# A change to a kernel

A Trainium2 kernel in raw Bass. Each change is traced through the code before it is run; then its result is given, and at the end why.

## The inputs

From the reference program:

~~~python
kernel_name = 'mk_lm_tower_d2_tok_ids256_r4_82a087'
~~~

The reference program's inputs, by name, type and shape:

~~~text
x: int32 [16, 128]
L0_tok_W: float32 [50257, 64]
L0_attn_Wq: float32 [64, 64]
L0_attn_Wk: float32 [64, 64]
L0_attn_Wv: float32 [64, 64]
L0_ffn_gamma: float32 [64]
L0_ffn_beta: float32 [64]
L0_ffn_Wr: float32 [64, 8]
L0_ffn_br: float32 [8]
L0_ffn_W1: float32 [8, 64, 128]
L0_ffn_b1: float32 [8, 128]
L0_ffn_W2: float32 [8, 128, 64]
L0_ffn_b2: float32 [8, 64]
L1_attn_Wq: float32 [64, 64]
L1_attn_bq: float32 [64]
L1_attn_Wk: float32 [64, 64]
L1_attn_bk: float32 [64]
L1_attn_Wv: float32 [64, 64]
L1_attn_bv: float32 [64]
L1_attn_Wg: float32 [64, 192]
L1_attn_bg: float32 [192]
L1_attn_input_bias: float32 [64]
L1_attn_norm_scale: float32 [64]
L1_ffn_route_id: int32 [64]
L1_ffn_Wi: float32 [128, 64]
L1_ffn_bi: float32 [128]
L1_ffn_Wr: float32 [2, 16, 128, 128]
L1_ffn_br: float32 [2, 16, 128]
L1_ffn_Ws: float32 [2, 1, 128, 128]
L1_ffn_bs: float32 [2, 1, 128]
L1_ffn_Wo: float32 [64, 128]
L1_ffn_bo: float32 [64]
~~~

## The kernel

This version passes the check below. Parts that the changes do not touch are left out, as marked.

~~~python
from contextlib import ExitStack
import numpy as np
import concourse.bass as bass
from concourse import mybir
P = 128
B = 16
D = 64
HALVES = 2
Q = 4
BQ = B // Q
PQ = BQ // HALVES
C = BQ * D
E = 8
HID = 128
NE1 = 16
L1 = 2
GROUPS = 64
GT = B * P // GROUPS
GQ = GROUPS // Q
PARTS = 3
LEVELS = 7
EPS = 1e-5
SCALE = D ** -0.5
MASKED = 1e10
ALU = mybir.AluOpType
ACT = mybir.ActivationFunctionType
# ... lines 27 to 29 left out
AX = mybir.AxisListType
C_ID = 0
C_CAUSAL = C_ID + P
C_SUM = C_CAUSAL + P
C_MASK = C_SUM + LEVELS * P
C_TIE = C_MASK + (LEVELS + 1) * P
C_RANK = C_TIE + E * E
C_POS = C_RANK + E
C_HALF = C_POS + D
C_POW = C_HALF + HALVES
C_ROW = C_POW + BQ
N_CONST = C_ROW + 1
(M_V0, M_F, M_I, M_Q, M_K, M_V, M_O) = range(7)
NM = 7
(K_GAMMA, K_BETA, K_BGI, K_IB, K_BGF, K_BQ, K_BK) = range(7)
NK = 7
R_BR = 0
R_NS = R_BR + E
R_BO = R_NS + D
R_BV = R_BO + D
R_BG = R_BV + D
NR = R_BG + D
W_W2 = 0
W_WO = W_W2 + E * D
W_B1 = W_WO + D
W_BI = W_B1 + E
NW = W_BI + 1
# ... lines 57 to 91 left out
def tower(nc, table, tokens, route, consts_d, pick_d, wqk_d, diag_d, wr_d, first_d, cols_d, rows_d, hid_d, b2_d,
          routed_d, shared_d, bias_d, shared_bias_d, out):
    with ExitStack() as ctx:
        def sb(name, shape, dt=F32):
            return ctx.enter_context(nc.sbuf_tensor(name, shape, dt))
        def sem(name):
            return ctx.enter_context(nc.semaphore(name))
        psum = ctx.enter_context(nc.psum_tensor("psum", [P, 8, 512], F32))
        turned_w = psum[:, 1, :].bitcast(BF16)
        consts = sb("consts", [P, N_CONST])
# ... lines 102 to 127 left out
        mv = sb("mv", [P, 4, B, 2])
# ... lines 129 to 132 left out
        xT = norm[:, 1, :]
# ... lines 134 to 142 left out
        logit = sb("logit", [P, 2, BQ, E])
        ge = work[:, 3, 0:2 * BQ * E * E].rearrange("p (a b e j) -> p a b e j", a=2, b=BQ, e=E)
        sel = sb("sel", [P, 2, BQ, E])
        back = sb("back", [P, 2, BQ, E])
# ... lines 147 to 158 left out
        sp = work[:, 3, :]
# ... lines 160 to 169 left out
        G = work[:, 0:4, :].rearrange("p (a n) (m c) -> p a (n m) c", a=2, c=C)
# ... lines 171 to 180 left out
        outs = kT
        tok_in = sem("tok_in")
        consts_in = sem("consts_in")
        small_in = sem("small_in")
        diag_in = sem("diag_in")
        first_in = sem("first_in")
        hid_in = sem("hid_in")
        route_in = sem("route_in")
        slots_in = sem("slots_in")
        embed_in = [sem(f"embed_in{q}") for q in range(Q)]
        out_done = sem("out_done")
        zeroed = sem("zeroed")
        score_w_ps = sem("score_w_ps")
        score_w_ok = sem("score_w_ok")
        setup_ok = sem("setup_ok")
        ln_stats = sem("ln_stats")
        ln_rstd = sem("ln_rstd")
        ln_out = sem("ln_out")
        xT_ps = sem("xT_ps")
        xT_ok = sem("xT_ok")
        z_ps = sem("z_ps")
        z_ok = sem("z_ok")
        pick_in = sem("pick_in")
# ... lines 204 to 262 left out
        a_order = sem("a_order")
        def qs(q):
            return slice(q * C, (q + 1) * C)
        def per_seq(ap, n=BQ, k=D):
            return ap.unsqueeze(2).to_broadcast([P, n, k])
        def repeated(ap, n, k):
            return ap.unsqueeze(1).to_broadcast([P, n, k])
        block = ctx.enter_context(nc.Block())
        @block.sync
        def _(sp):
            sp.dma_start(tok_sb[:, :], tokens).then_inc(tok_in, 16)
            sp.dma_start(wqk[:, :, :], wqk_d).then_inc(small_in, 16)
            sp.dma_start(consts[:, :], consts_d).then_inc(consts_in, 16)
            sp.dma_start(rows[:, :], rows_d.partition_broadcast(P)).then_inc(small_in, 16)
            sp.wait_ge(zeroed, 4)
            for n in range(HALVES):
                part = slice(n * D, (n + 1) * D)
                sp.dma_start(diag[part, :, part], diag_d).then_inc(diag_in, 16)
                sp.dma_start(router_w[part, n * E:(n + 1) * E], wr_d).then_inc(diag_in, 16)
                sp.dma_start(cols[part, :], cols_d).then_inc(diag_in, 16)
                sp.dma_start(first[part, :, :], first_d).then_inc(first_in, 16)
            sp.dma_start(hidw[:, :], hid_d).then_inc(hid_in, 16)
            sp.dma_start(pick[:, :, :].rearrange("p e m -> p (e m)"), pick_d).then_inc(pick_in, 16)
            for n in range(BQ):
                sp.dma_start(b2[n * E:(n + 1) * E, n * D:(n + 1) * D], b2_d).then_inc(pick_in, 16)
            sp.dma_start(route_sb[:, :], route.partition_broadcast(P)).then_inc(route_in, 16)
            sp.dma_start(shared[:, :], shared_d).then_inc(slots_in, 16)
            sp.dma_start(routed[:, :], routed_d).then_inc(slots_in, 16)
            for n in range(PARTS):
                sp.dma_start(bias_rows[32 * n:32 * n + NE1, :], bias_d).then_inc(bias_in, 16)
            sp.dma_start(bias_sh[:, :], shared_bias_d.partition_broadcast(P)).then_inc(bias_in, 16)
            for q in range(Q):
                sp.wait_ge(out_ok, q + 1)
                sp.dma_start(out[q * BQ:(q + 1) * BQ].rearrange("b t d -> t b d"),
                             outs[:, qs(q)].rearrange("p (b d) -> p b d", b=BQ)).then_inc(out_done, 16)
            sp.wait_ge(out_done, 16 * Q)
        @block.gpsimd
        def _(gp):
            def power(n, q, scale, shift, src, wait, done):
                seqs = slice(q * BQ, (q + 1) * BQ)
                gp.wait_ge(*wait)
                nc.gpsimd.tensor_scalar(var[:, n, seqs], src, scale, shift, ALU.mult, ALU.add).then_inc(g_order, 1)
                count[0] += 1
                gp.wait_ge(g_order, count[0])
                nc.gpsimd.tensor_tensor(rstd[:, n, seqs], var[:, n, seqs], consts[:, C_POW:C_POW + BQ],
                                        ALU.pow).then_inc(done, 1)
            count = [0]
            def norm_power(n, q):
                scale, shift = (1.0 + EPS, EPS * EPS) if n == 1 else (1.0, EPS)
                power(n, q, scale, shift, mv[:, n, q * BQ:(q + 1) * BQ, 1], (ln_stats, n * Q + q + 1), ln_rstd)
            gp.wait_ge(tok_in, 16)
            gp.wait_ge(consts_in, 16)
            for q in range(Q):
                for b in range(q * BQ, (q + 1) * BQ):
                    nc.gpsimd.indirect_dma_start(
                        out=h[:, b * D:(b + 1) * D], out_offset=None, in_=table,
                        in_offset=bass.IndirectOffsetOnAxis(ap=tok_sb[:, b:b + 1], axis=0),
                    ).then_inc(embed_in[q], 16)
                if q >= 1:
                    norm_power(0, q - 1)
            norm_power(0, Q - 1)
            for q in range(Q):
                norm_power(1, q)
            gp.wait_ge(slots_in, 32)
            gp.wait_ge(route_in, 16)
            for n in range(L1):
                nc.gpsimd.tensor_tensor(shared[:, n * HID:(n + 1) * HID], shared[:, n * HID:(n + 1) * HID],
                                        ident, ALU.add).then_inc(g_order, 1)
            count[0] += L1
            gp.wait_ge(g_order, count[0])
            W = L1 * HID
            def merge(q):
                slots = (slots_a, slots_b)[q // 2]
                if q >= 2:
                    gp.wait_ge(u_ps, 4 * (q + 1))
                with gp.Fori(0, GQ) as g:
                    expert = gp.value_load(route_sb[0:1, bass.ds(g + q * GQ, 1)], min_val=0, max_val=NE1 - 1)
                    nc.gpsimd.tensor_tensor(slots[:, bass.ds(g * W + q % 2 * GQ * W, W)],
                                            routed[:, bass.ds(expert * W, W)], shared[:, :],
                                            ALU.add).then_inc(slot_ok, 1)
            merge(0)
            merge(1)
            for q in range(Q):
                norm_power(2, q)
            def mask_levels(q):
                gp.wait_ge(score_ok, q + 1)
                if q >= 2:
                    gp.wait_ge(u_ps, 4 * (q - 1))
                for n in range(3, LEVELS + 1):
                    mask = consts[:, C_MASK + n * P:C_MASK + (n + 1) * P]
                    last = nc.gpsimd.tensor_tensor(
                        level_s[:, q % 2, n, :].rearrange("p (b t) -> p b t", b=BQ),
                        score[:, q % 2, :].rearrange("p (b t) -> p b t", b=BQ),
                        repeated(mask, BQ, P), ALU.mult)
                last.then_inc(level_s_ok, 1)
            def rms_power(q):
                power(4, q, 1.0 / D, 1e-8, var[:, 3, q * BQ:(q + 1) * BQ], (ms_ok, q + 1), rms_ok)
            mask_levels(0)
            for i in range(Q):
                if i + 1 < Q:
                    mask_levels(i + 1)
# ... lines 364 to 372 left out
        @block.scalar
        def _(act):
            def copy_xT(n, q):
                act.wait_ge(xT_ps, n * Q + q + 1)
                src = psum[:, q % 2, 0:C]
                if n == 3:
                    copy_apart(src, q, lambda o, i, part: nc.scalar.activation(o, i, ACT.Copy), xT_ok)
                elif n == 1:
                    def affine(o, i, part):
                        return nc.scalar.activation(o, i, ACT.Identity, bias=cols[part, K_BETA:K_BETA + 1],
                                                    scale=cols[part, K_GAMMA:K_GAMMA + 1])
                    affine(xT[:, qs(q)], src, slice(0, P))
                    copy_apart(src, q, affine, xT_ok)
                else:
                    nc.scalar.activation(xT[:, qs(q)], src, ACT.Copy).then_inc(xT_ok, 1)
            def copy_apart(src, q, copy, done):
                for n in range(HALVES):
                    part = slice(n * D, (n + 1) * D)
                    last = copy(apart[part, q, n, :], src[part], part)
                last.then_inc(done, 1)
            def copy_z(q):
                act.wait_ge(z_ps, q + 1)
                copy_apart(psum[:, 2, 0:C], q, lambda o, i, part: nc.scalar.activation(o, i, ACT.Copy), z_ok)
            def softmax_exp(q):
                act.wait_ge(s_bias, q + 1)
                if q >= 2:
                    act.wait_ge(av_ps, q - 1)
                for j in range(BQ):
                    k = q * BQ + j
                    last = nc.scalar.activation(prob[:, q % 2, j, :], sc[:, q % 2, j, :], ACT.Exp,
                                                bias=nbias[:, k:k + 1], scale=SCALE,
                                                accum_out=psums[:, k:k + 1])
                last.then_inc(prob_ok, 1)
            act.wait_ge(diag_in, 16 * 6)
            act.wait_ge(zeroed, 5)
            for i in range(Q + 2):
                if i < Q:
                    copy_xT(0, i)
                if 0 <= i - 1 < Q:
                    copy_z(i - 1)
                if 0 <= i - 2 < Q:
                    softmax_exp(i - 2)
            copy_xT(1, 0)
            def router_tanh(q):
                act.wait_ge(logit_off, q + 1)
                nc.scalar.activation(off[:, q % 2, :, :], off[:, q % 2, :, :], ACT.Tanh).then_inc(tanh_ok, 1)
            def copy_wT(q):
                act.wait_ge(wT_ps, q + 1)
                if q >= 2:
                    act.wait_ge(spread_ps, E * (q - 1))
                    act.wait_ge(y_ps, q - 1)
                nc.scalar.activation(wT_b[0:PARTS * E, q % 2, :], turned_w[0:PARTS * E, 0:512], ACT.Copy)
                nc.scalar.activation(wT_f[0:BQ * E, q % 2, :], psum[0:BQ * E, 1, C:C + P], ACT.Copy).then_inc(wT_ok, 1)
            def gelu(k):
                act.wait_ge(up_ps, k + 1)
                if k >= 4:
                    act.wait_ge(down_ps, k - 3)
                nc.scalar.activation(hid[:, k % 4, :], psum[:, 3 + k % 2, :], ACT.Gelu,
                                     bias=hidw[:, W_B1 + k % E:W_B1 + k % E + 1]).then_inc(up_ok, 1)
            def copy_yT(q):
                act.wait_ge(down_ps, E * (q + 1))
                if q >= 2:
                    act.wait_ge(y_ps, q - 1)
                nc.scalar.activation(yT[:, q % 2, :], psum[:, 7, 0:C], ACT.Copy).then_inc(yT_ok, 1)
            act.wait_ge(hid_in, 16)
            act.wait_ge(zeroed, 6)
            router_tanh(0)
            copy_wT(0)
            for k in range(Q * E):
                q, e = k // E, k % E
                gelu(k)
                if e == 0 and q + 1 < Q:
                    copy_xT(1, q + 1)
                if e == 2 and q >= 1:
                    copy_yT(q - 1)
                if e == 4 and q + 1 < Q:
                    router_tanh(q + 1)
                if e == 7 and q + 1 < Q:
                    copy_wT(q + 1)
            copy_yT(Q - 1)
            act.wait_ge(setup_ok, 1)
            def gates(q):
                act.wait_ge(gates_ps, q + 1)
                nc.scalar.activation(li[:, qs(q)], psum[:, 2 + q % 2 * 3, 0:C], ACT.Tanh, bias=cols2[:, 0:1],
                                     scale=0.1)
                nc.scalar.activation(sp[:, qs(q)], psum[:, 2 + q % 2 * 3, C:2 * C], ACT.Relu,
                                     bias=cols[:, K_BGF:K_BGF + 1])
                nc.scalar.activation(fs[:, qs(q)], psum[:, 2 + q % 2 * 3, C:2 * C], ACT.Abs,
                                     bias=cols[:, K_BGF:K_BGF + 1])
                nc.scalar.activation(kT[:, qs(q)], psum[:, 3 + q % 2 * 3, 0:C], ACT.Identity, bias=cols2[:, 2:3],
                                     scale=SCALE).then_inc(gates_read, 1)
            def copy_score(q):
                act.wait_ge(score_ps, q + 1)
# ... lines 466 to 490 left out
            def decays(q):
                act.wait_ge(expo_ok, q + 1)
                nc.scalar.activation(fs[:, qs(q)], phi[:, qs(q)], ACT.Exp)
                nc.scalar.activation(li[:, qs(q)], li[:, qs(q)], ACT.Exp).then_inc(decay_ok, 1)
# ... lines 495 to 545 left out
        @block.tensor
        def _(pe):
            def transpose_x(n, q):
                k = n * Q + q
                pe.wait_ge(ln_out, k + 1)
                if k >= 2:
                    pe.wait_ge(xT_ok, k - 1)
                for b in range(PQ):
                    last = nc.tensor.transpose(psum[:, q % 2, b * P:(b + 1) * P],
                                               xn[:, q * C + b * P:q * C + (b + 1) * P], ident)
                last.then_inc(xT_ps, 1)
            pe.wait_ge(consts_in, 16)
            pe.wait_ge(small_in, 32)
            for n in range(HALVES):
                last = nc.tensor.matmul(psum[n * D:(n + 1) * D, 7, 0:D], wqk[:, 0, :], wqk[:, 1, :],
                                        start=True, stop=True)
            last.then_inc(score_w_ps, 1)
            def project(q):
                pe.wait_ge(xT_ok, q + 1)
                if q >= 1:
                    pe.wait_ge(z_ok, q)
                nc.tensor.matmul(psum[:, 2, 0:C], score_w[:, :], xT[:, qs(q)], start=True, stop=True).then_inc(z_ps, 1)
            def scores(q):
                pe.wait_ge(z_ok, q + 1)
                if q >= 2:
                    pe.wait_ge(s_masked, q - 1)
                for b in range(PQ):
                    last = nc.tensor.matmul(psum[:, 5 + q % 2, b * 2 * P:(b + 1) * 2 * P],
                                            xT[:, q * C + b * P:q * C + (b + 1) * P],
                                            apart[:, q, :, b * P:(b + 1) * P], start=True, stop=True)
                last.then_inc(s_ps, 1)
                if q >= 2:
                    pe.wait_ge(vs_ok, q - 1)
                for b in range(PQ):
                    last = nc.tensor.matmul(psum[:, 3 + q % 2, b * P:(b + 1) * P],
                                            xT[:, q * C + b * P:q * C + (b + 1) * P], diag[:, M_V0, :],
                                            start=True, stop=True)
                last.then_inc(v_ps, 1)
            def attend(q):
                pe.wait_ge(prob_ok, q + 1)
                pe.wait_ge(vs_ok, q + 1)
                if q >= 1:
                    pe.wait_ge(av_added, q)
                for b in range(PQ):
                    for n in range(HALVES):
                        at = slice(b * P + n * D, b * P + (n + 1) * D)
                        last = nc.tensor.matmul(psum[:, 7, at], prob[:, q % 2, b * HALVES + n, :],
                                                vs[:, q % 2, at], start=True, stop=True)
                last.then_inc(av_ps, 1)
            pe.wait_ge(score_w_ok, 2)
            pe.wait_ge(diag_in, 16 * 6)
            for i in range(Q + 3):
                if i < Q:
                    transpose_x(0, i)
                if 0 <= i - 1 < Q:
                    project(i - 1)
                if 0 <= i - 2 < Q:
                    scores(i - 2)
                if 0 <= i - 3 < Q:
                    attend(i - 3)
            def router(q):
                pe.wait_ge(xT_ok, Q + q + 1)
                if q == 0:
                    pe.wait_ge(xT_ok, Q)
                else:
                    pe.wait_ge(wT_ok, q)
                for b in range(PQ):
                    last = nc.tensor.matmul(psum[:, 1, b * HALVES * E:(b + 1) * HALVES * E],
                                            xT[:, q * C + b * P:q * C + (b + 1) * P], router_w[:, :],
                                            start=True, stop=True)
                last.then_inc(logit_ps, 1)
            def turn_weights(q):
                pe.wait_ge(weights_ok, q + 1)
                for b in range(PQ):
                    for n in range(HALVES):
                        at = (n * PQ + b) * P
                        nc.tensor.transpose(turned_w[0:PARTS * E, at:at + P],
                                            wsplit[:, q % 2, b * HALVES + n, :, :].rearrange("p a e -> p (a e)"),
                                            ident_b)
                nc.tensor.transpose(psum[0:BQ * E, 1, C:C + P],
                                    wfull[:, q % 2, :, :].rearrange("p b e -> p (b e)"), ident).then_inc(wT_ps, 1)
            def up(k):
                if k == 0:
                    pe.wait_ge(first_in, 32)
                    pe.wait_ge(vs_ok, Q)
                if k >= 2:
                    pe.wait_ge(up_ok, k - 1)
                nc.tensor.matmul(psum[:, 3 + k % 2, :], first[:, k % E, :],
                                 apart[:, k // E, :, :].rearrange("p h c -> p (h c)"),
                                 start=True, stop=True).then_inc(up_ps, 1)
            def spread(k):
                if k == 0:
                    pe.wait_ge(s_masked, Q)
                if k % E == 0:
                    pe.wait_ge(wT_ok, k // E + 1)
                if k >= 2:
                    pe.wait_ge(weigh_ok, k - 1)
                nc.tensor.matmul(psum[:, 5 + k % 2, :], pick[:, k % E, :], wT_b[:, k // E % 2, :],
                                 start=True, stop=True).then_inc(spread_ps, 1)
            def down(k):
                pe.wait_ge(weigh_ok, k + 1)
                if k == 0:
                    pe.wait_ge(av_added, Q)
                    pe.wait_ge(hid_in, 16)
                elif k % E == 0:
                    pe.wait_ge(yT_ok, k // E)
                e = k % E
                for n in range(HALVES):
                    last = nc.tensor.matmul(psum[n * D:(n + 1) * D, 7, 0:C],
                                            hidw[:, W_W2 + e * D:W_W2 + (e + 1) * D],
                                            hid[:, k % 4, n * C:(n + 1) * C], start=e == 0, stop=e == E - 1)
                last.then_inc(down_ps, 1)
            def experts_out(q):
                pe.wait_ge(yT_ok, q + 1)
                if q >= 1:
                    pe.wait_ge(y_added, q)
                nc.tensor.matmul(psum[:, 2, 0:C], wT_f[:, q % 2, :], b2[:, :], start=True, stop=False,
                                 skip_group_check=True)
                for b in range(PQ):
                    last = nc.tensor.matmul(psum[:, 2, b * P:(b + 1) * P], yT[:, q % 2, b * P:(b + 1) * P], ident,
                                            start=False, stop=b == PQ - 1, skip_group_check=True)
                last.then_inc(y_ps, 1)
            pe.wait_ge(pick_in, 16 * (1 + BQ))
            transpose_x(1, 0)
            router(0)
            turn_weights(0)
            pe.wait_ge(z_ok, Q)
            for k in range(Q * E + 2):
                q, e = k // E, k % E
                if k < Q * E:
                    up(k)
                    spread(k)
                if k >= 2:
                    down(k - 2)
# ... lines 680 to 682 left out
                    router(q + 1)
                if e == 3 and q >= 1:
                    experts_out(q - 1)
                if e == 6 and q + 1 < Q:
                    turn_weights(q + 1)
            experts_out(Q - 1)
            def gates(q):
                pe.wait_ge(xT_ok, 2 * Q + q + 1)
                if q == 0:
                    pe.wait_ge(y_added, Q)
                    pe.wait_ge(up_ok, Q * E)
                    pe.wait_ge(weigh_ok, Q * E)
                    pe.wait_ge(yT_ok, Q)
                if q >= 2:
                    pe.wait_ge(gates_read, q - 1)
                for k, (bank, at) in zip((M_I, M_F, M_K), ((2, 0), (2, C), (3, 0))):
                    nc.tensor.matmul(psum[:, bank + q % 2 * 3, at:at + C], diag[:, k, :], xT[:, qs(q)],
                                     start=True, stop=True)
                if q >= 1:
                    pe.wait_ge(q_ok, q)
                last = nc.tensor.matmul(psum[:, 4, 0:C], diag[:, M_Q, :], xT[:, qs(q)], start=True, stop=True)
                last.then_inc(gates_ps, 1)
                if q >= 1:
                    pe.wait_ge(vo_ok, q)
                for b in range(PQ):
                    last = nc.tensor.matmul(psum[:, 7, b * 2 * P:(b + 1) * 2 * P],
                                            xT[:, q * C + b * P:q * C + (b + 1) * P],
                                            diag[:, M_V:M_O + 1, :].rearrange("p m c -> p (m c)"),
                                            start=True, stop=True)
                last.then_inc(vo_ps, 1)
            def score(q):
                pe.wait_ge(gates_read, q + 1)
                pe.wait_ge(q_ok, q + 1)
                if q < 2:
                    pe.wait_ge(gates_read, Q)
                else:
                    pe.wait_ge(score_ok, q - 1)
                for b in range(PQ):
                    last = nc.tensor.matmul(psum[:, 5 + q % 2, b * 2 * P:(b + 1) * 2 * P],
                                            kT[:, q * C + b * P:q * C + (b + 1) * P],
                                            apart[:, q, :, b * P:(b + 1) * P], start=True, stop=True)
                last.then_inc(score_ps, 1)
# ... lines 725 to 756 left out
            def arguments(q, n):
                k = 4 * q + n
                if q == 0 and n == 0:
                    pe.wait_ge(decay_t, Q)
                    pe.wait_ge(xT_ok, 3 * Q)
                if k >= 2:
                    pe.wait_ge(G_ok, k - 1)
                for j in range(min(2, LEVELS - 2 * n)):
                    at = C_SUM + (2 * n + j) * P
                    last = nc.tensor.matmul(psum[:, k % 2, j * C:(j + 1) * C], consts[:, at:at + P],
                                            phi_t[:, q, :], start=True, stop=True)
                last.then_inc(arg_ps, 1)
# ... lines 769 to 793 left out
                if i < 2:
                    score(i + 2)
            def feed_first(q):
                pe.wait_ge(xT_ok, 3 * Q + q + 1)
                if q == 0:
                    pe.wait_ge(u_read, 4 * Q)
                else:
                    pe.wait_ge(f0_ok, q)
                nc.tensor.matmul(psum[:, 2, :], first[:, E, :], apart[:, q, :, :].rearrange("p h c -> p (h c)"),
                                 start=True, stop=True).then_inc(f0_ps, 1)
# ... lines 804 to 866 left out
        def _(dve):
            count = [0]
            def link(ins):
                count[0] += 1
                ins.then_inc(v_order, 1)
                dve.wait_ge(v_order, count[0])
# ... lines 873 to 895 left out
            def feed_biases():
                dve.wait_ge(route_in, 16)
                link(nc.vector.tensor_copy(route_f[:, :], route_sb[:, :]))
                nc.vector.tensor_scalar(one_hot[:, :].rearrange("p (g t) -> p g t", g=GROUPS),
                                        per_seq(route_f[:, :], GROUPS, GT), consts[:, C_ROW:C_ROW + 1], None,
                                        ALU.is_equal).then_inc(hot_ok, 1)
                dve.wait_ge(bias_in, 16 * (PARTS + 1))
                link(nc.vector.tensor_tensor(bias_rows[:, :], bias_rows[:, :], bias_sh[:, :], ALU.add))
                for n, spans in enumerate((((0, P),), ((32, 64), (64, P)), ((64, P),))):
                    for lo, hi in spans:
                        if n > 0:
                            link(nc.vector.tensor_tensor(bias_rows[lo:hi, :], bias_rows[lo:hi, :],
                                                         bias_b[lo:hi, :], ALU.subtract))
                        link(nc.vector.tensor_copy(bias_b[lo:hi, :], bias_rows[lo:hi, :]))
                nc.vector.memset(route_f[:, 0:1], 0.0).then_inc(hot_ok, 1)
            def stats(n, q):
                for b in range(q * BQ, (q + 1) * BQ):
                    last = nc.vector.bn_stats(bn[:, b, :], h[:, b * D:(b + 1) * D])
                link(last)
                for b in range(q * BQ, (q + 1) * BQ):
                    last = nc.vector.bn_aggr(mv[:, n, b, :], bn[:, b, :])
                last.then_inc(ln_stats, 1)
            def normalise(n, q):
                dve.wait_ge(ln_rstd, n * Q + q + 1)
                for b in range(q * BQ, (q + 1) * BQ):
                    last = nc.vector.tensor_scalar(xn[:, b * D:(b + 1) * D], h[:, b * D:(b + 1) * D],
                                                   mv[:, n, b, 0:1], rstd[:, n, b:b + 1], ALU.subtract, ALU.mult)
                last.then_inc(ln_out, 1)
            def embed(q):
                dve.wait_ge(embed_in[q], 16 * BQ)
                link(nc.vector.tensor_tensor(h[:, qs(q)].rearrange("p (b d) -> p b d", b=BQ),
                                             h[:, qs(q)].rearrange("p (b d) -> p b d", b=BQ),
                                             repeated(consts[:, C_POS:C_POS + D], BQ, D), ALU.add))
                stats(0, q)
            def softmax_bias(q):
                dve.wait_ge(s_ps, q + 1)
                if q >= 2:
                    dve.wait_ge(prob_ok, q - 1)
                nc.vector.tensor_tensor(sc[:, q % 2, :, :],
                                        psum[:, 5 + q % 2, :].rearrange("p (b t) -> p b t", b=BQ),
                                        repeated(consts[:, C_CAUSAL:C_CAUSAL + P], BQ, P),
                                        ALU.subtract).then_inc(s_masked, 1)
                dve.wait_ge(s_masked, q + 1)
                seqs = slice(q * BQ, (q + 1) * BQ)
                link(nc.vector.tensor_reduce(nmax[:, seqs], sc[:, q % 2, :, :], AX.X, ALU.max, negate=True))
                nc.vector.tensor_scalar(nbias[:, seqs], nmax[:, seqs], SCALE, None, ALU.mult).then_inc(s_bias, 1)
            def scale_v(q):
                seqs = slice(q * BQ, (q + 1) * BQ)
                dve.wait_ge(prob_ok, q + 1)
                link(nc.vector.reciprocal(rsum[:, seqs], psums[:, seqs]))
                dve.wait_ge(v_ps, q + 1)
                if q >= 2:
                    dve.wait_ge(av_ps, q - 1)
                nc.vector.tensor_tensor(vs[:, q % 2, :].rearrange("p (b d) -> p b d", b=BQ),
                                        psum[:, 3 + q % 2, 0:C].rearrange("p (b d) -> p b d", b=BQ),
                                        per_seq(rsum[:, seqs]), ALU.mult).then_inc(vs_ok, 1)
            def add_attention(q):
                dve.wait_ge(av_ps, q + 1)
                nc.vector.tensor_tensor(h[:, qs(q)], psum[:, 7, 0:C], h[:, qs(q)], ALU.add).then_inc(av_added, 1)
                dve.wait_ge(av_added, q + 1)
                stats(1, q)
            dve.wait_ge(consts_in, 16)
            for i in range(Q + 4):
                if i < Q:
                    embed(i)
                if 0 <= i - 1 < Q:
                    normalise(0, i - 1)
                if 0 <= i - 3 < Q:
                    softmax_bias(i - 3)
                if 0 <= i - 4 < Q:
                    scale_v(i - 4)
                    add_attention(i - 4)
                if 0 <= i - 5 < Q:
                    normalise(1, i - 5)
            normalise(1, Q - 1)
            def choose(q):
                a = q % 2
                lg, cmp, se, bk = logit[:, a], ge[:, a], sel[:, a], back[:, a]
                dve.wait_ge(logit_ps, q + 1)
                link(nc.vector.tensor_tensor(lg, psum[:, 1, 0:BQ * E].rearrange("p (b e) -> p b e", b=BQ),
                                             repeated(rows[:, R_BR:R_BR + E], BQ, E), ALU.add))
                link(nc.vector.tensor_tensor(cmp, lg.unsqueeze(2).to_broadcast([P, BQ, E, E]),
                                             lg.unsqueeze(3).to_broadcast([P, BQ, E, E]), ALU.is_ge))
                flat = cmp.rearrange("p b e j -> p b (e j)")
                link(nc.vector.tensor_tensor(flat, flat, repeated(consts[:, C_TIE:C_TIE + E * E], BQ, E * E),
                                             ALU.mult))
                nc.vector.tensor_reduce(se, cmp, AX.X, ALU.add)
                link(nc.vector.tensor_reduce(bk, cmp.rearrange("p b e j -> p b j e"), AX.X, ALU.add))
                link(nc.vector.tensor_tensor(se, se, bk, ALU.subtract))
                link(nc.vector.tensor_tensor(se, se, repeated(consts[:, C_RANK:C_RANK + E], BQ, E), ALU.is_lt))
                link(nc.vector.tensor_tensor(bk, se, lg, ALU.mult))
                link(nc.vector.tensor_reduce(lsum[:, a, :], bk, AX.X, ALU.add))
                link(nc.vector.tensor_scalar(lsum[:, a, :], lsum[:, a, :], 0.5, None, ALU.mult))
                nc.vector.tensor_tensor(off[:, a], lg, per_seq(lsum[:, a, :], BQ, E), ALU.subtract).then_inc(logit_off, 1)
            def weights(q):
                a = q % 2
                dve.wait_ge(tanh_ok, q + 1)
                if q >= 2:
                    dve.wait_ge(wT_ps, q - 1)
                link(nc.vector.tensor_scalar(off[:, a], off[:, a], 0.5, 0.5, ALU.mult, ALU.add))
                link(nc.vector.tensor_tensor(wfull[:, a], off[:, a], sel[:, a], ALU.mult))
                link(nc.vector.tensor_copy(wsplit[:, a, :, 0, :], wfull[:, a]))
                link(nc.vector.tensor_tensor(wrest[:, a], wfull[:, a], wsplit[:, a, :, 0, :], ALU.subtract))
                link(nc.vector.tensor_copy(wsplit[:, a, :, 1, :], wrest[:, a]))
                link(nc.vector.tensor_tensor(wrest[:, a], wrest[:, a], wsplit[:, a, :, 1, :], ALU.subtract))
                nc.vector.tensor_copy(wsplit[:, a, :, 2, :], wrest[:, a]).then_inc(weights_ok, 1)
            def weigh(k):
                dve.wait_ge(up_ok, k + 1)
                dve.wait_ge(spread_ps, k + 1)
                nc.vector.tensor_tensor(hid[:, k % 4, :], psum[:, 5 + k % 2, :], hid[:, k % 4, :],
                                        ALU.mult).then_inc(weigh_ok, 1)
            def add_experts(q):
                dve.wait_ge(y_ps, q + 1)
                nc.vector.tensor_tensor(h[:, qs(q)], psum[:, 2, 0:C], h[:, qs(q)], ALU.add).then_inc(y_added, 1)
                dve.wait_ge(y_added, q + 1)
                stats(2, q)
            choose(0)
            weights(0)
            for k in range(Q * E):
                q, e = k // E, k % E
                weigh(k)
                if e == 2 and q + 1 < Q:
                    choose(q + 1)
                if e == 4 and q + 1 < Q:
                    weights(q + 1)
                if e == 3 and q >= 1:
                    add_experts(q - 1)
                if e == 5 and q >= 1:
                    normalise(2, q - 1)
            feed_biases()
            add_experts(Q - 1)
# ... lines 1027 to 1041 left out
                def two(tile):
                    return tile[:, qs(q)].rearrange("p (b t) -> p b t", b=PQ)
# ... lines 1044 to 1118 left out
            def add_recurrence(q):
                seqs = slice(q * BQ, (q + 1) * BQ)
                g3 = gated[:, q % 2, :].rearrange("p (b d) -> p b d", b=BQ)
                dve.wait_ge(rms_ok, q + 1)
                link(nc.vector.tensor_tensor(g3, g3, per_seq(rstd[:, 4, seqs]), ALU.mult))
                link(nc.vector.tensor_tensor(g3, g3, repeated(rows[:, R_NS:R_NS + D], BQ, D), ALU.mult))
                link(nc.vector.tensor_tensor(h[:, qs(q)], h[:, qs(q)], gated[:, q % 2, :], ALU.add))
                stats(3, q)
# ... lines 1127 to 1138 left out
            add_recurrence(Q - 1)
            normalise(3, Q - 2)
            normalise(3, Q - 1)
            dve.wait_ge(ln_out, 4 * Q)
            for q in range(Q):
                last = nc.vector.tensor_tensor(h[:, qs(q)].rearrange("p (b d) -> p b d", b=BQ),
                                               h[:, qs(q)].rearrange("p (b d) -> p b d", b=BQ),
# ... lines 1146 to 1161 left out
def kernel(**inputs):
# ... lines 1163 to 1191 left out
    for name, x in arrays.items():
        x = np.ascontiguousarray(x)
        feeds[f"in_{name}"] = x
        args.append(nc.dram_tensor(f"in_{name}", x.shape, mybir.dt.from_np(x.dtype), kind="ExternalInput").ap())
    out = nc.dram_tensor("out_0", (B, P, D), F32, kind="ExternalOutput").ap()
# ... lines 1197 to 1200 left out
~~~

## The check

Each version is built for the chip and then run in the instruction-level simulator with its race detector on. The run must end, and the outputs must be finite and agree with the reference within bounds. A version can fail by a data race, a semaphore race, a deadlock, NaN or inf, wrong values, a read of memory that it has not written, or a refusal by the build. The simulator fills memory that was never written with NaN and refuses most reads of bytes that still belong to an earlier tile.

## Change 1, to the kernel above

~~~diff
--- before.py
+++ after.py
@@ -30,15 +30,15 @@
 AX = mybir.AxisListType
 C_ID = 0
 C_CAUSAL = C_ID + P
-C_SUM = C_CAUSAL + P
-C_MASK = C_SUM + LEVELS * P
-C_TIE = C_MASK + (LEVELS + 1) * P
+C_TIE = C_CAUSAL + P
 C_RANK = C_TIE + E * E
 C_POS = C_RANK + E
 C_HALF = C_POS + D
 C_POW = C_HALF + HALVES
 C_ROW = C_POW + BQ
-N_CONST = C_ROW + 1
+C_SUM = C_ROW + 1
+C_MASK = C_SUM + LEVELS * P
+N_CONST = C_MASK + (LEVELS + 1) * P
 (M_V0, M_F, M_I, M_Q, M_K, M_V, M_O) = range(7)
 NM = 7
 (K_GAMMA, K_BETA, K_BGI, K_IB, K_BGF, K_BQ, K_BK) = range(7)
@@ -181,6 +181,7 @@
         outs = kT
         tok_in = sem("tok_in")
         consts_in = sem("consts_in")
+        levels_in = sem("levels_in")
         small_in = sem("small_in")
         diag_in = sem("diag_in")
         first_in = sem("first_in")
@@ -193,11 +194,11 @@
         score_w_ps = sem("score_w_ps")
         score_w_ok = sem("score_w_ok")
         setup_ok = sem("setup_ok")
-        ln_stats = sem("ln_stats")
-        ln_rstd = sem("ln_rstd")
-        ln_out = sem("ln_out")
-        xT_ps = sem("xT_ps")
-        xT_ok = sem("xT_ok")
+        ln_stats = [sem(f"ln_stats{n}") for n in range(4)]
+        ln_rstd = [sem(f"ln_rstd{n}") for n in range(4)]
+        ln_out = [sem(f"ln_out{n}") for n in range(4)]
+        xT_ps = [sem(f"xT_ps{n}") for n in range(4)]
+        xT_ok = [sem(f"xT_ok{n}") for n in range(4)]
         z_ps = sem("z_ps")
         z_ok = sem("z_ok")
         pick_in = sem("pick_in")
@@ -272,7 +273,7 @@
         def _(sp):
             sp.dma_start(tok_sb[:, :], tokens).then_inc(tok_in, 16)
             sp.dma_start(wqk[:, :, :], wqk_d).then_inc(small_in, 16)
-            sp.dma_start(consts[:, :], consts_d).then_inc(consts_in, 16)
+            sp.dma_start(consts[:, 0:C_SUM], consts_d[:, 0:C_SUM]).then_inc(consts_in, 16)
             sp.dma_start(rows[:, :], rows_d.partition_broadcast(P)).then_inc(small_in, 16)
             sp.wait_ge(zeroed, 4)
             for n in range(HALVES):
@@ -283,6 +284,7 @@
                 sp.dma_start(first[part, :, :], first_d).then_inc(first_in, 16)
             sp.dma_start(hidw[:, :], hid_d).then_inc(hid_in, 16)
             sp.dma_start(pick[:, :, :].rearrange("p e m -> p (e m)"), pick_d).then_inc(pick_in, 16)
+            sp.wait_ge(embed_in[Q - 1], 16 * BQ)
             for n in range(BQ):
                 sp.dma_start(b2[n * E:(n + 1) * E, n * D:(n + 1) * D], b2_d).then_inc(pick_in, 16)
             sp.dma_start(route_sb[:, :], route.partition_broadcast(P)).then_inc(route_in, 16)
@@ -291,6 +293,7 @@
             for n in range(PARTS):
                 sp.dma_start(bias_rows[32 * n:32 * n + NE1, :], bias_d).then_inc(bias_in, 16)
             sp.dma_start(bias_sh[:, :], shared_bias_d.partition_broadcast(P)).then_inc(bias_in, 16)
+            sp.dma_start(consts[:, C_SUM:], consts_d[:, C_SUM:]).then_inc(levels_in, 16)
             for q in range(Q):
                 sp.wait_ge(out_ok, q + 1)
                 sp.dma_start(out[q * BQ:(q + 1) * BQ].rearrange("b t d -> t b d"),
@@ -309,19 +312,25 @@
             count = [0]
             def norm_power(n, q):
                 scale, shift = (1.0 + EPS, EPS * EPS) if n == 1 else (1.0, EPS)
-                power(n, q, scale, shift, mv[:, n, q * BQ:(q + 1) * BQ, 1], (ln_stats, n * Q + q + 1), ln_rstd)
-            gp.wait_ge(tok_in, 16)
-            gp.wait_ge(consts_in, 16)
-            for q in range(Q):
+                power(n, q, scale, shift, mv[:, n, q * BQ:(q + 1) * BQ, 1], (ln_stats[n], q + 1), ln_rstd[n])
+            def gather(q):
                 for b in range(q * BQ, (q + 1) * BQ):
                     nc.gpsimd.indirect_dma_start(
                         out=h[:, b * D:(b + 1) * D], out_offset=None, in_=table,
                         in_offset=bass.IndirectOffsetOnAxis(ap=tok_sb[:, b:b + 1], axis=0),
                     ).then_inc(embed_in[q], 16)
-                if q >= 1:
-                    norm_power(0, q - 1)
-            norm_power(0, Q - 1)
-            for q in range(Q):
+            gp.wait_ge(tok_in, 16)
+            gather(0)
+            gather(1)
+            gp.wait_ge(consts_in, 16)
+            norm_power(0, 0)
+            gather(2)
+            norm_power(0, 1)
+            gather(3)
+            norm_power(0, 2)
+            norm_power(1, 0)
+            norm_power(0, 3)
+            for q in range(1, Q):
                 norm_power(1, q)
             gp.wait_ge(slots_in, 32)
             gp.wait_ge(route_in, 16)
@@ -331,18 +340,17 @@
             count[0] += L1
             gp.wait_ge(g_order, count[0])
             W = L1 * HID
-            def merge(q):
+            def merge(q, first_g=0, n_g=GQ):
                 slots = (slots_a, slots_b)[q // 2]
                 if q >= 2:
                     gp.wait_ge(u_ps, 4 * (q + 1))
-                with gp.Fori(0, GQ) as g:
+                with gp.Fori(first_g, first_g + n_g) as g:
                     expert = gp.value_load(route_sb[0:1, bass.ds(g + q * GQ, 1)], min_val=0, max_val=NE1 - 1)
                     nc.gpsimd.tensor_tensor(slots[:, bass.ds(g * W + q % 2 * GQ * W, W)],
                                             routed[:, bass.ds(expert * W, W)], shared[:, :],
                                             ALU.add).then_inc(slot_ok, 1)
-            merge(0)
-            merge(1)
             for q in range(Q):
+                merge(q // 2, q % 2 * (GQ // 2), GQ // 2)
                 norm_power(2, q)
             def mask_levels(q):
                 gp.wait_ge(score_ok, q + 1)
@@ -357,6 +365,7 @@
                 last.then_inc(level_s_ok, 1)
             def rms_power(q):
                 power(4, q, 1.0 / D, 1e-8, var[:, 3, q * BQ:(q + 1) * BQ], (ms_ok, q + 1), rms_ok)
+            gp.wait_ge(levels_in, 16)
             mask_levels(0)
             for i in range(Q):
                 if i + 1 < Q:
@@ -373,18 +382,18 @@
         @block.scalar
         def _(act):
             def copy_xT(n, q):
-                act.wait_ge(xT_ps, n * Q + q + 1)
+                act.wait_ge(xT_ps[n], q + 1)
                 src = psum[:, q % 2, 0:C]
                 if n == 3:
-                    copy_apart(src, q, lambda o, i, part: nc.scalar.activation(o, i, ACT.Copy), xT_ok)
+                    copy_apart(src, q, lambda o, i, part: nc.scalar.activation(o, i, ACT.Copy), xT_ok[3])
                 elif n == 1:
                     def affine(o, i, part):
                         return nc.scalar.activation(o, i, ACT.Identity, bias=cols[part, K_BETA:K_BETA + 1],
                                                     scale=cols[part, K_GAMMA:K_GAMMA + 1])
                     affine(xT[:, qs(q)], src, slice(0, P))
-                    copy_apart(src, q, affine, xT_ok)
+                    copy_apart(src, q, affine, xT_ok[1])
                 else:
-                    nc.scalar.activation(xT[:, qs(q)], src, ACT.Copy).then_inc(xT_ok, 1)
+                    nc.scalar.activation(xT[:, qs(q)], src, ACT.Copy).then_inc(xT_ok[n], 1)
             def copy_apart(src, q, copy, done):
                 for n in range(HALVES):
                     part = slice(n * D, (n + 1) * D)
@@ -405,13 +414,12 @@
                 last.then_inc(prob_ok, 1)
             act.wait_ge(diag_in, 16 * 6)
             act.wait_ge(zeroed, 5)
-            for i in range(Q + 2):
+            for i in range(Q + 1):
                 if i < Q:
                     copy_xT(0, i)
-                if 0 <= i - 1 < Q:
-                    copy_z(i - 1)
-                if 0 <= i - 2 < Q:
-                    softmax_exp(i - 2)
+                    copy_z(i)
+                if i >= 1:
+                    softmax_exp(i - 1)
             copy_xT(1, 0)
             def router_tanh(q):
                 act.wait_ge(logit_off, q + 1)
@@ -436,19 +444,22 @@
                 nc.scalar.activation(yT[:, q % 2, :], psum[:, 7, 0:C], ACT.Copy).then_inc(yT_ok, 1)
             act.wait_ge(hid_in, 16)
             act.wait_ge(zeroed, 6)
+            gelu(0)
+            gelu(1)
             router_tanh(0)
             copy_wT(0)
-            for k in range(Q * E):
+            copy_xT(1, 1)
+            for k in range(2, Q * E):
                 q, e = k // E, k % E
                 gelu(k)
-                if e == 0 and q + 1 < Q:
-                    copy_xT(1, q + 1)
-                if e == 2 and q >= 1:
+                if e == 1:
+                    copy_wT(q)
+                    if q + 1 < Q:
+                        copy_xT(1, q + 1)
+                if e == 3 and q >= 1:
                     copy_yT(q - 1)
-                if e == 4 and q + 1 < Q:
+                if e == 7 and q + 1 < Q:
                     router_tanh(q + 1)
-                if e == 7 and q + 1 < Q:
-                    copy_wT(q + 1)
             copy_yT(Q - 1)
             act.wait_ge(setup_ok, 1)
             def gates(q):
@@ -546,14 +557,15 @@
         @block.tensor
         def _(pe):
             def transpose_x(n, q):
-                k = n * Q + q
-                pe.wait_ge(ln_out, k + 1)
-                if k >= 2:
-                    pe.wait_ge(xT_ok, k - 1)
+                pe.wait_ge(ln_out[n], q + 1)
+                if q >= 2:
+                    pe.wait_ge(xT_ok[n], q - 1)
+                elif n >= 1:
+                    pe.wait_ge(xT_ok[n - 1], Q - 1 + q)
                 for b in range(PQ):
                     last = nc.tensor.transpose(psum[:, q % 2, b * P:(b + 1) * P],
                                                xn[:, q * C + b * P:q * C + (b + 1) * P], ident)
-                last.then_inc(xT_ps, 1)
+                last.then_inc(xT_ps[n], 1)
             pe.wait_ge(consts_in, 16)
             pe.wait_ge(small_in, 32)
             for n in range(HALVES):
@@ -561,7 +573,7 @@
                                         start=True, stop=True)
             last.then_inc(score_w_ps, 1)
             def project(q):
-                pe.wait_ge(xT_ok, q + 1)
+                pe.wait_ge(xT_ok[0], q + 1)
                 if q >= 1:
                     pe.wait_ge(z_ok, q)
                 nc.tensor.matmul(psum[:, 2, 0:C], score_w[:, :], xT[:, qs(q)], start=True, stop=True).then_inc(z_ps, 1)
@@ -594,19 +606,17 @@
                 last.then_inc(av_ps, 1)
             pe.wait_ge(score_w_ok, 2)
             pe.wait_ge(diag_in, 16 * 6)
-            for i in range(Q + 3):
+            for i in range(Q + 2):
+                if i >= 2:
+                    attend(i - 2)
                 if i < Q:
                     transpose_x(0, i)
-                if 0 <= i - 1 < Q:
-                    project(i - 1)
-                if 0 <= i - 2 < Q:
-                    scores(i - 2)
-                if 0 <= i - 3 < Q:
-                    attend(i - 3)
+                    project(i)
+                    scores(i)
             def router(q):
-                pe.wait_ge(xT_ok, Q + q + 1)
+                pe.wait_ge(xT_ok[1], q + 1)
                 if q == 0:
-                    pe.wait_ge(xT_ok, Q)
+                    pe.wait_ge(xT_ok[0], Q)
                 else:
                     pe.wait_ge(wT_ok, q)
                 for b in range(PQ):
@@ -628,6 +638,8 @@
                 if k == 0:
                     pe.wait_ge(first_in, 32)
                     pe.wait_ge(vs_ok, Q)
+                if k % E == 0:
+                    pe.wait_ge(xT_ok[1], k // E + 1)
                 if k >= 2:
                     pe.wait_ge(up_ok, k - 1)
                 nc.tensor.matmul(psum[:, 3 + k % 2, :], first[:, k % E, :],
@@ -668,12 +680,15 @@
             pe.wait_ge(pick_in, 16 * (1 + BQ))
             transpose_x(1, 0)
             router(0)
+            up(0)
+            up(1)
             turn_weights(0)
             pe.wait_ge(z_ok, Q)
             for k in range(Q * E + 2):
                 q, e = k // E, k % E
+                if k + 2 < Q * E:
+                    up(k + 2)
                 if k < Q * E:
-                    up(k)
                     spread(k)
                 if k >= 2:
                     down(k - 2)
@@ -683,11 +698,11 @@
                     router(q + 1)
                 if e == 3 and q >= 1:
                     experts_out(q - 1)
-                if e == 6 and q + 1 < Q:
+                if e == 7 and q + 1 < Q:
                     turn_weights(q + 1)
             experts_out(Q - 1)
             def gates(q):
-                pe.wait_ge(xT_ok, 2 * Q + q + 1)
+                pe.wait_ge(xT_ok[2], q + 1)
                 if q == 0:
                     pe.wait_ge(y_added, Q)
                     pe.wait_ge(up_ok, Q * E)
@@ -757,8 +772,9 @@
             def arguments(q, n):
                 k = 4 * q + n
                 if q == 0 and n == 0:
+                    pe.wait_ge(levels_in, 16)
                     pe.wait_ge(decay_t, Q)
-                    pe.wait_ge(xT_ok, 3 * Q)
+                    pe.wait_ge(xT_ok[2], Q)
                 if k >= 2:
                     pe.wait_ge(G_ok, k - 1)
                 for j in range(min(2, LEVELS - 2 * n)):
@@ -794,7 +810,7 @@
                 if i < 2:
                     score(i + 2)
             def feed_first(q):
-                pe.wait_ge(xT_ok, 3 * Q + q + 1)
+                pe.wait_ge(xT_ok[3], q + 1)
                 if q == 0:
                     pe.wait_ge(u_read, 4 * Q)
                 else:
@@ -914,13 +930,13 @@
                 link(last)
                 for b in range(q * BQ, (q + 1) * BQ):
                     last = nc.vector.bn_aggr(mv[:, n, b, :], bn[:, b, :])
-                last.then_inc(ln_stats, 1)
+                last.then_inc(ln_stats[n], 1)
             def normalise(n, q):
-                dve.wait_ge(ln_rstd, n * Q + q + 1)
+                dve.wait_ge(ln_rstd[n], q + 1)
                 for b in range(q * BQ, (q + 1) * BQ):
                     last = nc.vector.tensor_scalar(xn[:, b * D:(b + 1) * D], h[:, b * D:(b + 1) * D],
                                                    mv[:, n, b, 0:1], rstd[:, n, b:b + 1], ALU.subtract, ALU.mult)
-                last.then_inc(ln_out, 1)
+                last.then_inc(ln_out[n], 1)
             def embed(q):
                 dve.wait_ge(embed_in[q], 16 * BQ)
                 link(nc.vector.tensor_tensor(h[:, qs(q)].rearrange("p (b d) -> p b d", b=BQ),
@@ -955,22 +971,21 @@
                 dve.wait_ge(av_added, q + 1)
                 stats(1, q)
             dve.wait_ge(consts_in, 16)
-            for i in range(Q + 4):
+            for i in range(Q + 2):
                 if i < Q:
                     embed(i)
+                if i >= 2:
+                    scale_v(i - 2)
+                    add_attention(i - 2)
+                if i < Q:
+                    normalise(0, i)
                 if 0 <= i - 1 < Q:
-                    normalise(0, i - 1)
-                if 0 <= i - 3 < Q:
-                    softmax_bias(i - 3)
-                if 0 <= i - 4 < Q:
-                    scale_v(i - 4)
-                    add_attention(i - 4)
-                if 0 <= i - 5 < Q:
-                    normalise(1, i - 5)
-            normalise(1, Q - 1)
-            def choose(q):
+                    softmax_bias(i - 1)
+                if i >= 2:
+                    normalise(1, i - 2)
+            def compare(q):
                 a = q % 2
-                lg, cmp, se, bk = logit[:, a], ge[:, a], sel[:, a], back[:, a]
+                lg, cmp = logit[:, a], ge[:, a]
                 dve.wait_ge(logit_ps, q + 1)
                 link(nc.vector.tensor_tensor(lg, psum[:, 1, 0:BQ * E].rearrange("p (b e) -> p b e", b=BQ),
                                              repeated(rows[:, R_BR:R_BR + E], BQ, E), ALU.add))
@@ -979,10 +994,16 @@
                 flat = cmp.rearrange("p b e j -> p b (e j)")
                 link(nc.vector.tensor_tensor(flat, flat, repeated(consts[:, C_TIE:C_TIE + E * E], BQ, E * E),
                                              ALU.mult))
+            def rank(q):
+                a = q % 2
+                cmp, se, bk = ge[:, a], sel[:, a], back[:, a]
                 nc.vector.tensor_reduce(se, cmp, AX.X, ALU.add)
                 link(nc.vector.tensor_reduce(bk, cmp.rearrange("p b e j -> p b j e"), AX.X, ALU.add))
                 link(nc.vector.tensor_tensor(se, se, bk, ALU.subtract))
                 link(nc.vector.tensor_tensor(se, se, repeated(consts[:, C_RANK:C_RANK + E], BQ, E), ALU.is_lt))
+            def centre(q):
+                a = q % 2
+                lg, se, bk = logit[:, a], sel[:, a], back[:, a]
                 link(nc.vector.tensor_tensor(bk, se, lg, ALU.mult))
                 link(nc.vector.tensor_reduce(lsum[:, a, :], bk, AX.X, ALU.add))
                 link(nc.vector.tensor_scalar(lsum[:, a, :], lsum[:, a, :], 0.5, None, ALU.mult))
@@ -1009,18 +1030,24 @@
                 nc.vector.tensor_tensor(h[:, qs(q)], psum[:, 2, 0:C], h[:, qs(q)], ALU.add).then_inc(y_added, 1)
                 dve.wait_ge(y_added, q + 1)
                 stats(2, q)
-            choose(0)
+            compare(0)
+            rank(0)
+            centre(0)
             weights(0)
             for k in range(Q * E):
                 q, e = k // E, k % E
                 weigh(k)
                 if e == 2 and q + 1 < Q:
-                    choose(q + 1)
+                    compare(q + 1)
+                if e == 3 and q + 1 < Q:
+                    rank(q + 1)
                 if e == 4 and q + 1 < Q:
+                    centre(q + 1)
+                if e == 6 and q + 1 < Q:
                     weights(q + 1)
-                if e == 3 and q >= 1:
+                if e == 5 and q >= 1:
                     add_experts(q - 1)
-                if e == 5 and q >= 1:
+                if e == 7 and q >= 1:
                     normalise(2, q - 1)
             feed_biases()
             add_experts(Q - 1)
@@ -1139,7 +1166,7 @@
             add_recurrence(Q - 1)
             normalise(3, Q - 2)
             normalise(3, Q - 1)
-            dve.wait_ge(ln_out, 4 * Q)
+            dve.wait_ge(ln_out[3], Q)
             for q in range(Q):
                 last = nc.vector.tensor_tensor(h[:, qs(q)].rearrange("p (b d) -> p b d", b=BQ),
                                                h[:, qs(q)].rearrange("p (b d) -> p b d", b=BQ),
~~~

### Trace

1. The hunks in order.
 - Constants: C_TIE to C_ROW move forward; C_SUM and C_MASK move to the tail of `consts`.
 - Semaphores: `levels_in` is new; `ln_stats`, `ln_rstd`, `ln_out`, `xT_ps`, `xT_ok` become lists of 4.
 - Sync: `consts` is loaded in two pieces; a wait on `embed_in[Q - 1]` precedes the `b2` DMAs.
 - GpSimd: gathers and norm powers interleave; `merge` is cut into halves of 8 groups; `levels_in` is waited before `mask_levels`.
 - ScalarE: prologue skew shortened; `gelu(0)`, `gelu(1)` first; `copy_xT`, `copy_wT`, `copy_yT`, `router_tanh` move.
 - TensorE: `attend` leads its trip; `up` runs two ahead (banks 3, 4); `turn_weights` moves to e == 7; `levels_in` is waited in `arguments`.
 - VectorE: prologue skew; `choose` becomes `compare`, `rank`, `centre`; `weights`, `add_experts`, `normalise(2)` move.

2. Constants. C_TIE=256, C_RANK=320, C_POS=328, C_HALF=392, C_POW=394, C_ROW=398, C_SUM=399, C_MASK=399+896=1295, N_CONST=1295+1024=2319. Old: 256+896+1024+64+8+64+2+4+1=2319. The size is unchanged. `shape_constants` is left out and `kernel` partly; the printed lines index by name.

3. Semaphore number: five single ones become 20, plus `levels_in`, so 16 more. About 59 left-out lines plus the printed ones give roughly 90 before, within the 256 that the Trainium skill's overview gives.

4. Renamed waits. `transpose_x(1,0)`: before, k=4 needed xT_ok 3; now `xT_ok[n - 1], Q - 1 + q` = 3. For q=1 it is 4, before k=5 also 4. For q=2: `xT_ok[1]` >= 1, before total 5. They match for every n. Each list element has one producing engine, so different producers cannot meet one wait.

5. GpSimd and VectorE prologue: can they block each other? GpSimd: gather 0, 1, power(0,0), gather 2, power(0,1), gather 3, power(0,2), power(1,0), power(0,3). VectorE i=0: embed(0), normalise(0,0). i=1: embed(1), normalise(0,1), softmax_bias(0). i=2: embed(2), scale_v(0), add_attention(0) (ln_stats[1]=1), normalise(0,2), softmax_bias(1), normalise(1,0). Power(0,2) needs embed(2), ahead of everything in i=2. Power(1,0) needs add_attention(0), ahead of embed(3). Power(0,3) needs embed(3), reached after normalise(1,0), which power(1,0) has served. No cycle.

6. TensorE and ScalarE prologue. TensorE i=2 starts with attend(0): prob_ok 1 comes from softmax_exp(0) on ScalarE i=1, after copy_z(1), which needs project(1) from TensorE i=1. vs_ok 1 comes from scale_v(0), VectorE i=2. Then transpose_x(0,2) needs ln_out[0]=3, behind add_attention(0), served by attend(0). i=3: attend(1) needs prob_ok 2 (ScalarE i=2, s_bias 2 from VectorE i=2). i=5: attend(3) needs prob_ok 4 from softmax_exp(3) at ScalarE i=4, s_bias 4 at VectorE i=4. It closes.

7. Buffers there. softmax_exp(2) overwrites prob slot 0 after av_ps 1; scale_v(2) overwrites vs slot 0 after av_ps 1; scores(2) overwrites banks 5 and 3 after s_masked 1 and vs_ok 1; bank 7 is held by av_added. normalise(1,0) writes xn after av_ps 1, whose matmul follows transpose_x(0,0) in order, and the Trainium skill's TensorE page says matmuls complete in program order.

8. Sync wait: `embed_in[Q - 1]` >= 64 needs gather(3), which needs embed(1). That needs consts and gathers only, all issued earlier. The `b2` and `slots_in` DMAs come after and feed nothing in that chain. It passes.

9. Expert loop, first trips. up(0) and up(1) write banks 3 and 4 after vs_ok 4 and xT_ok[1] 1. ScalarE does gelu(0), gelu(1), router_tanh(0), copy_wT(0), then copy_xT(1,1) before gelu(2). TensorE k=0: up(2) needs up_ok 1; spread(0) needs wT_ok 1. k=1: up(3) needs up_ok 2. k=2: up(4) needs gelu(2), so transpose_x(1,1) must be issued at e 0 or 1. Its call site is left out; the old ScalarE copy directly after gelu(8q) fits e == 0. The printed lines show no fault.

10. Middle boundary, q=1. TensorE k=7: up(9) needs up_ok 8; down(5) needs weigh_ok 6; turn_weights(1) needs weights(1), after weigh(6), which needs router_tanh(1) after gelu(7). gelu(7) needs down_ps 4, given at k=5. Then gelu(8) needs down_ps 5 and gelu(9) needs down_ps 6, exactly down(5). copy_wT(1) follows, and TensorE k=8 spread(8) gets wT_ok 2. Does down(8) at k=10 waiting for yT_ok 1 block? copy_yT(0) follows gelu(11), which needs up(11), issued at k=9, and down_ps 8, meaning down(7) at k=9. Exact, no cycle.

11. Rest of the loop. experts_out(0) at k=11 has yT_ok 1; copy_wT(2) at gelu(17) needs spread_ps 8 and y_ps 1; add_experts(0) after weigh(13) and normalise(2,0) after weigh(15) need power(2,0), behind only merge(0, 0, 8). Last trips: `k + 2 < Q * E` stops at up(31), with down(30) and down(31) at k=32 and 33.

12. Bank 1 holds turned weights in fp32 columns 0:256, the same as odd transposes. copy_wT(q) is now later than before; could a transpose overwrite it? spread(8q) waits wT_ok q+1 before a transpose in that trip, and router(q+1) waits wT_ok q+1. Apart reads of up(8) are covered by the new `xT_ok[1], k // E + 1`. hid slot k%4 is held by down_ps k-3.

13. The choose split: cmp, se, bk, lg stay in parity slots and each piece ends with a linked instruction. Between them only weigh (hid), and from q=1 no other writer of work[:,3], runs on VectorE in the printed lines.

14. merge halves: q=0..3 give merge(0,0,8), merge(0,8,8), merge(1,0,8), merge(1,8,8), so groups 0 to 31 in order and slot_ok still totals 32 before the second merges.

15. Readers of the tail of `consts`: `arguments` waits levels_in, and `mask_levels` for n 3 to 7 sits after a GpSimd wait. Masks 0 to 2 are not read in a printed line; any reader of them would be left out, and no VectorE or ScalarE wait on levels_in is added. A reader placed behind arg_ps or level_s_ok would be ordered through TensorE or GpSimd. This cannot be settled from the printed text.

16. Weighing: no printed line gives a race, a cycle or a wrong value. The riskiest new access is the tail of `consts`, closed for the printed readers by `gp.wait_ge(levels_in, 16)` and `pe.wait_ge(levels_in, 16)`. A pass is expected, with an unordered left-out mask read as the chief doubt.

Verdict before the run: it passes the check (chance of passing: 68 in 100).

### Result

The version passed the check.

## Why change 1 passed

A near version deadlocked:

~~~text
DeadlockException: Deadlock detected!
simulate(): machine quiescent with 30 timeline(s) still parked — deadlock:
  core 0 I-154: parked on SemWait { wait: SyncWait { sync_type: semaphore, id: 118, ant_name: Some("ln_stats"), wait_mode: sem_ge_imm, wait_value: Some(5), wait_reg: None }, receive_overhead_ns: 35 }
  core 0 I-1955: parked on SemWait { wait: SyncWait { sync_type: semaphore, id: 119, ant_name: Some("ln_rstd"), wait_mode: sem_ge_imm, wait_value: Some(5), wait_reg: None }, receive_overhead_ns: 7 }
[cut]
~~~

From that version to this one (the hunks that bear on the fault; 9 others are left out):

~~~diff
--- before.py
+++ after.py
@@ -195,9 +195,9 @@
         score_w_ok = sem("score_w_ok")
         setup_ok = sem("setup_ok")
-        ln_stats = sem("ln_stats")
-        ln_rstd = sem("ln_rstd")
-        ln_out = sem("ln_out")
-        xT_ps = sem("xT_ps")
-        xT_ok = sem("xT_ok")
+        ln_stats = [sem(f"ln_stats{n}") for n in range(4)]
+        ln_rstd = [sem(f"ln_rstd{n}") for n in range(4)]
+        ln_out = [sem(f"ln_out{n}") for n in range(4)]
+        xT_ps = [sem(f"xT_ps{n}") for n in range(4)]
+        xT_ok = [sem(f"xT_ok{n}") for n in range(4)]
         z_ps = sem("z_ps")
         z_ok = sem("z_ok")
@@ -313,5 +313,5 @@
             def norm_power(n, q):
                 scale, shift = (1.0 + EPS, EPS * EPS) if n == 1 else (1.0, EPS)
-                power(n, q, scale, shift, mv[:, n, q * BQ:(q + 1) * BQ, 1], (ln_stats, n * Q + q + 1), ln_rstd)
+                power(n, q, scale, shift, mv[:, n, q * BQ:(q + 1) * BQ, 1], (ln_stats[n], q + 1), ln_rstd[n])
             def gather(q):
                 for b in range(q * BQ, (q + 1) * BQ):
@@ -558,12 +558,13 @@
         def _(pe):
             def transpose_x(n, q):
-                k = n * Q + q
-                pe.wait_ge(ln_out, k + 1)
-                if k >= 2:
-                    pe.wait_ge(xT_ok, k - 1)
+                pe.wait_ge(ln_out[n], q + 1)
+                if q >= 2:
+                    pe.wait_ge(xT_ok[n], q - 1)
+                elif n >= 1:
+                    pe.wait_ge(xT_ok[n - 1], Q - 1 + q)
                 for b in range(PQ):
                     last = nc.tensor.transpose(psum[:, q % 2, b * P:(b + 1) * P],
                                                xn[:, q * C + b * P:q * C + (b + 1) * P], ident)
-                last.then_inc(xT_ps, 1)
+                last.then_inc(xT_ps[n], 1)
             pe.wait_ge(consts_in, 16)
             pe.wait_ge(small_in, 32)
@@ -930,11 +931,11 @@
                 for b in range(q * BQ, (q + 1) * BQ):
                     last = nc.vector.bn_aggr(mv[:, n, b, :], bn[:, b, :])
-                last.then_inc(ln_stats, 1)
+                last.then_inc(ln_stats[n], 1)
             def normalise(n, q):
-                dve.wait_ge(ln_rstd, n * Q + q + 1)
+                dve.wait_ge(ln_rstd[n], q + 1)
                 for b in range(q * BQ, (q + 1) * BQ):
                     last = nc.vector.tensor_scalar(xn[:, b * D:(b + 1) * D], h[:, b * D:(b + 1) * D],
                                                    mv[:, n, b, 0:1], rstd[:, n, b:b + 1], ALU.subtract, ALU.mult)
-                last.then_inc(ln_out, 1)
+                last.then_inc(ln_out[n], 1)
             def embed(q):
                 dve.wait_ge(embed_in[q], 16 * BQ)
~~~

The riskiest place is the layer-norm handshake. VectorE now runs layer 1 of quarter 0 before layer 0 of quarter 3: in trip i=2 it does `add_attention(i - 2)` and `normalise(1, i - 2)`, and `embed(3)` comes only in trip 3.

In the near version one `ln_stats` counted every layer. By then it held 4: three from `embed` 0 to 2 and one from `stats(1, 0)`. GpSimd's `norm_power(1, 0)` waited for `n * Q + q + 1` = 5. The fifth increment belonged to `embed(3)`, behind `normalise(1, 0)`, which waited for `ln_rstd` 5 while only three powers had been done. The message shows both waits, `ln_stats` and `ln_rstd`, each with `wait_value: Some(5)`; no other printed wait asks for 5 on either semaphore, so these are this pair.

Here `(ln_stats[n], q + 1)` and `dve.wait_ge(ln_rstd[n], q + 1)` ask only for 1 on layer 1's own semaphore, which `stats(1, 0)` and `norm_power(1, 0)` supply. The deciding rule comes from the code: a running total names an event only while increments occur in the numbered order.

By the same count, `normalise(1, 0)` would have supplied the fourth `ln_out`, letting `transpose_x(0, 3)` start before `normalise(0, 3)` (not run). `pe.wait_ge(ln_out[n], q + 1)` closes that.

On a chip. No chip run of this version is shown, and a pass in the simulator leaves that open.

The trace in hindsight. The forecast was right. Step 5 decided it by ordering both queues, and step 4 checked the renamed totals; neither says that a shared total would have stuck at 4 against 5.

Step 8 is false in "needs consts and gathers only": `embed(1)` also stands behind `normalise(0, 0)`, which waits for `ln_rstd[0]` 1 from `norm_power(0, 0)`. That power follows gathers 0 and 1, so no cycle arises.

Step 13 is false in "each piece ends with a linked instruction": `compare` and `rank` do, but `centre` ends with the write of `off`, which only increments `logit_off`. No fault follows, since `weights` touches `off` only after `tanh_ok`, which ScalarE gives after waiting for `logit_off`.

Step 11 is loose where it lets `add_experts(0)` need power(2,0): it waits for `y_ps` 1 and supplies the `ln_stats[2]` that the power waits for. Only `normalise(2, 0)` needs the power.

The other counts hold on recounting. Steps 9 and 12 rest on the left-out call of `transpose_x`, step 13 partly on unseen writers, and step 15 on possible unseen mask readers. The pass settles these, including step 15's doubt, for this simulator run only.

To carry over. When a change interleaves two layers that share a running-total semaphore, list the increments in the producer's new order and compare each wait's number with the event it is meant to name. Check that a semaphore split per layer rebases every wait, including those that reach back to the previous layer.
